# A change to a kernel

A Trainium2 kernel in raw Bass. Each change is traced through the code before it is run; then its result is given, and at the end why.

## The inputs

From the reference program:

~~~python
kernel_name = 'mk_sandwich_d2_jaxref_r8_2873a3'
~~~

The reference program's inputs, by name, type and shape:

~~~text
L0_attn_X: float32 [8, 256, 128]
L0_attn_Wq: float32 [128, 1024]
L0_attn_Wk: float32 [128, 256]
L0_attn_Wv: float32 [128, 256]
L0_attn_Wpost: float32 [1024, 128]
L0_ffn_router_w: float32 [128, 16]
L0_ffn_router_b: float32 [16]
L0_ffn_w1: float32 [16, 128, 256]
L0_ffn_b1: float32 [16, 256]
L0_ffn_w2: float32 [16, 256, 128]
L0_ffn_b2: float32 [16, 128]
L1_attn_ln_w: float32 [4, 128]
L1_attn_ln_b: float32 [4, 128]
L1_attn_in_w: float32 [4, 128, 644]
L1_attn_conv_w: float32 [4, 4, 384]
L1_attn_conv_b: float32 [4, 384]
L1_attn_dt_bias: float32 [4, 4]
L1_attn_A_log: float32 [4, 4]
L1_attn_Dp: float32 [4, 4]
L1_attn_norm_w: float32 [4, 256]
L1_attn_out_w: float32 [4, 256, 128]
L1_ffn_g1: float32 [128]
L1_ffn_be1: float32 [128]
L1_ffn_mix_w: float32 [128, 128]
L1_ffn_mix_b: float32 [128]
L1_ffn_g2: float32 [128]
L1_ffn_be2: float32 [128]
L1_ffn_router_w: float32 [128, 8]
L1_ffn_w1: float32 [8, 128, 512]
L1_ffn_b1: float32 [8, 512]
L1_ffn_w2: float32 [8, 512, 128]
L1_ffn_b2: float32 [8, 128]
~~~

## The kernel

This version passes the check below. Parts that the changes do not touch are left out, as marked.

~~~python
from contextlib import ExitStack
import concourse.bass as bass
from concourse import mybir
F32 = mybir.dt.float32
F32R = mybir.dt.float32r
ALU = mybir.AluOpType
ACT = mybir.ActivationFunctionType
AX = mybir.AxisListType
P = 128
EPS = 1e-5
def wait(eng, sem, value):
    if isinstance(value, int) and value <= 0:
        return
    eng.wait_ge(sem, value)
def rolled(eng, times, body):
    body(0)
    if times > 1:
        with eng.Fori(1, times) as i:
            body(i)
def chain(eng, sem, start=0):
    count = [start]
    def link(ins):
        count[0] += 1
        ins.then_inc(sem, 1)
        eng.wait_ge(sem, count[0])
    link.count = count
    return link
class Memory:
# ... lines 29 to 37 left out
    def sb(self, name, shape, dt=F32):
        return self.tensors.enter_context(self.nc.sbuf_tensor(name, shape, dt))
    def sem(self, name):
        if self.sems is None:
            return self.ctx.enter_context(self.nc.semaphore(name))
        self.sems.append(self.nc.alloc_semaphore(name=name))
        return self.sems[-1]
def layer_norm_stats(v, mem, name, src, ready=lambda t: None):
    bn, merged = mem.sem(name + "_bn"), mem.sem(name + "_merged")
    for half in range(2):
        tiles = range(8 * half, 8 * half + 8)
        for t in tiles:
            ready(t)
            v.bn_stats(mem.stats[:, t, :], src(t)).then_inc(bn, 1)
        v.wait_ge(bn, 8 * half + 8)
        for t in tiles:
            v.bn_aggr(mem.mv[:, t, :], mem.stats[:, t, :]).then_inc(merged, 1)
        v.wait_ge(merged, 8 * half + 8)
        v.tensor_scalar(mem.var[:, 8 * half:8 * half + 8], mem.mv[:, 8 * half:8 * half + 8, 1], EPS, None,
                        ALU.add).then_inc(mem.var_ready, 1)
def layer_norm_power(g, mem, rstd_ready):
    for half in range(2):
        cols = slice(8 * half, 8 * half + 8)
        g.wait_ge(mem.var_ready, half + 1)
        g.tensor_tensor(mem.rstd[:, cols], mem.var[:, cols], mem.neg_half[:, cols], ALU.pow).then_inc(rstd_ready, 1)
def attention(nc, mem, x_all, w):
    NB, TPB = 8, 2
    NT = NB * TPB
    G, W, E = 4, 4, 64
# ... lines 67 to 131 stand in the diff
    O = ps[:, 6, 0:256].rearrange("p (w e) -> p w e", w=W)
# ... lines 133 to 138 stand in the diff
    names = "qk_mm q_sb k_sb s_mm max_ready p_ready t_mm pT_act pT_dve o_mm r_ready a_ready aT_mm aT_sb"
    s = {n: mem.sem("a1_" + n) for n in names.split()}
    with nc.Block() as block:
        def steps(eng, emit, lag):
            def body(b):
                for j in range(STEPS):
                    def back(l, j=j):
                        if j >= l:
                            return b * STEPS + (j - l), j - l, b
                        if isinstance(b, int) and b == 0:
                            return None
                        return b * STEPS + (j - l), j - l + STEPS, b - 1
                    emit(back, (b, j))
# ... lines 152 to 158 left out
                        return None
                    return NB * STEPS + j - l, STEPS + j - l, NB - 1
                emit(back, None)
        @block.tensor
# ... lines 163 to 170 stand in the diff
                if st == 0:
                    last = pe.matmul(Kp, w["Wkk"][:, g, :, :].rearrange("p r e -> p (r e)"),
                                     nT[:, bass.ds(b * 256, 256)], start=True, stop=True)
                last.then_inc(s["qk_mm"], 1)
            def emit(back, here):
                now = back(0)
                if now:
                    k, j, b = now
                    if j + 1 < STEPS:
# ... lines 180 to 192 stand in the diff
                    pe.wait_ge(s["pT_act"], k2 + 1)
                    pe.wait_ge(s["pT_dve"], k2 + 1)
                    wait(pe, s["aT_sb"], k2)
                    for h in range(W):
                        for tt in range(TPB):
                            last = pe.matmul(O[:, h, :], pT[:, j2 % 2, tt, h, :],
                                             V[:, b2 * TPB + tt, j2 // 2, :], start=(tt == 0), stop=(tt == 1))
# ... lines 200 to 218 left out
        def _(a):
            def emit(back, here):
# ... lines 221 to 230 left out
                if back(1):
# ... lines 232 to 234 left out
                    a.copy(pT[:, j1 % 2, 0, :, :], T[:, 0, :, :]).then_inc(s["pT_act"], 1)
            steps(a, emit, 1)
        @block.vector
        def _(v):
            def copies(k, j, b):
# ... lines 240 to 248 stand in the diff
                    v.wait_ge(s["s_mm"], k + 1)
                    wait(v, s["p_ready"], k - 1)
                    v.tensor_reduce(nm[:, j % 2, :], S[:, j % 2, :, :], AX.X, ALU.max,
# ... lines 252 to 256 left out
                if back(2):
# ... lines 258 to 264 left out
                    v.tensor_tensor(At[:, j2 % 2, :].rearrange("p (w e) -> p w e", w=W), O,
                                    rden[:].rearrange("p (w o) -> p w o", o=1).broadcast_to([P, W, E]),
                                    ALU.mult).then_inc(s["a_ready"], 1)
# ... lines 268 to 272 left out
                if back(2):
                    v.wait_ge(s["aT_mm"], k2 + 1)
                    g, st = j2 // 2, j2 % 2
                    v.tensor_copy(AT[:, 2 * g:2 * g + 2, bass.ds(b2 * 256 + st * P, P)], ATp).then_inc(s["aT_sb"], 1)
            copies(0, 0, 0)
            steps(v, emit, 2)
    CH = NT // 4
    PTs = mem.stage_c
    r_all = mem.tokens_a
    n = {k: mem.sem("a2_" + k) for k in "p_mm p_sb pt_mm n_sb r_sb".split()}
# ... lines 283 to 320 stand in the diff
    mem.var_ready = mem.sem(name + "_var")
    def add(eng, q):
        eng.wait_ge(norm_step, 4 * q + 4)
        part = slice(4 * q, 4 * q + 4)
        return eng.tensor_tensor(x_all[:, part, :], x_all[:, part, :], r_all[:, part, :], ALU.add).then_inc(x_step, 1)
    with nc.Block() as block:
        @block.vector
        def _(v):
            layer_norm_stats(v, mem, name, lambda t: r_all[:, t, :])
            for t in range(16):
                v.wait_ge(rstd_ready, t // 8 + 1)
                v.tensor_scalar(r_all[:, t, :], r_all[:, t, :], mem.mv[:, t, 0:1], mem.rstd[:, t:t + 1],
                                ALU.subtract, ALU.mult).then_inc(norm_step, 1)
            for q in (2, 3):
                add(v, q)
            v.wait_ge(x_step, 4)
        @block.gpsimd
        def _(g):
            layer_norm_power(g, mem, rstd_ready)
            for q in (0, 1):
# ... lines 341 to 361 stand in the diff
                v.tensor_tensor(parts[1][:, group(g)], nT[:, group(g)], parts[0][:, group(g)].bitcast(F32),
                                ALU.subtract).then_inc(low_sb, 1)
            for g in range(GROUPS):
                v.wait_ge(rstd_ready, g // 2 + 1)
                wait(v, nT_mm, g - 1)
                for u in range(4):
                    t = 4 * g + u
                    v.tensor_scalar(ntile[:, g % 2, u, :], x_all[:, t, :], mem.mv[:, t, 0:1], mem.rstd[:, t:t + 1],
                                    ALU.subtract, ALU.mult).then_inc(n_ready, 1)
                if parts and g:
                    low(g - 1)
            if parts:
                low(GROUPS - 1)
                v.wait_ge(low_sb, GROUPS)
            if add_to is not None:
                for g in range(GROUPS):
                    v.wait_ge(l_mm, g + 1)
                    tiles = add_to[:, 4 * g:4 * g + 4, :].rearrange("p t d -> p (t d)")
                    v.tensor_tensor(tiles, tiles, results[:, group(g)], ALU.add).then_inc(sum_sb, 1)
                v.wait_ge(sum_sb, GROUPS)
        @block.gpsimd
        def _(g):
            layer_norm_power(g, mem, rstd_ready)
        @block.tensor
        def _(pe):
# ... lines 387 to 395 stand in the diff
            for g in range(GROUPS):
                pe.wait_ge(n_ready, 4 * g + 4)
                wait(pe, nT_sb, g - 1)
                if parts:
                    wait(pe, high_sb, g - 1)
                for u in range(4):
                    last = pe.transpose(ps[:, g % 2, u * P:(u + 1) * P], ntile[:, g % 2, u, :], ident[:])
                last.then_inc(nT_mm, 1)
                if g:
                    product(g - 1)
            product(GROUPS - 1)
        @block.scalar
        def _(a):
            def copied(dst, g, done):
                if pre is None:
# ... lines 411 to 421 stand in the diff
    N = NT * experts
    def tile3(x):
        return x[:, 0:N].rearrange("p (t e) -> p t e", e=experts)
    def over_experts(x):
        return x.rearrange("p (t o) -> p t o", o=1).broadcast_to([P, NT, experts])
    L, above, equal, seen, gates = (tile3(x) for x in (mem.r_logits, mem.r_above, mem.r_equal, mem.r_seen, mem.gates))
    best = mem.best
    small = mem.r_small
    centred, exp_ready, gates_ready = (mem.sem(name + "_" + s) for s in ("centred", "exp_ready", "gates_ready"))
    cT_mm, cT_sb, b_mm, acc_ready = (mem.sem(name + "_" + s) for s in ("cT_mm", "cT_sb", "b_mm", "acc_ready"))
    best_ready = mem.sem(name + "_best")
    cT = mem.gatesT
    with nc.Block() as block:
        @block.vector
        def _(v):
            link = chain(v, mem.sem(name + "_route_step"))
# ... lines 438 to 443 left out
            for t in range(NT):
                v.max(best[:, t, :], L[:, t, :]).then_inc(best_ready, 1)
            v.wait_ge(best_ready, NT)
# ... lines 447 to 458 left out
            v.wait_ge(exp_ready, 1)
# ... lines 460 to 463 left out
            v.tensor_tensor(gates, gates, over_experts(small[:, 3, :]), ALU.mult).then_inc(gates_ready, 1)
        @block.scalar
        def _(a):
            a.wait_ge(centred, 1)
            a.activation(mem.r_exp[:, 0:N], mem.r_exp[:, 0:N], ACT.Exp).then_inc(exp_ready, 1)
            for q in range(4):
                a.wait_ge(cT_mm, q + 1)
                a.copy(cT[0:experts, q * 512:(q + 1) * 512], ps[0:experts, 3 + q % 2, :]).then_inc(cT_sb, 1)
            for q in range(4):
                a.wait_ge(b_mm, q + 1)
                a.copy(acc[:, 4 * q:4 * q + 4, :].rearrange("p t d -> p (t d)"), ps[:, 5 + q % 2, :]).then_inc(acc_ready, 1)
        @block.tensor
        def _(pe):
            pe.wait_ge(gates_ready, 1)
            for q in range(4):
                wait(pe, cT_sb, q - 1)
                for u in range(4):
                    last = pe.transpose(ps[0:experts, 3 + q % 2, u * P:(u + 1) * P], gates[:, 4 * q + u, :], ident[:])
                last.then_inc(cT_mm, 1)
            for q in range(4):
                pe.wait_ge(cT_sb, q + 1)
                wait(pe, acc_ready, q - 1)
                for u in range(4):
                    t = 4 * q + u
# ... lines 488 to 494 stand in the diff
    ps = mem.ps
    W1, W2, Hs = mem.W1, mem.W2, mem.hidden
    H = ps[:, 0:4, :].rearrange("p (s h) t -> p s h t", s=2)
    Y = ps[:, 4:6, :]
    w_in = [mem.sem(f"{name}_w_in{u}") for u in range(2)]
    h_mm, h_sb, y_mm, acc_done = (mem.sem(name + "_" + s) for s in ("h_mm", "h_sb", "y_mm", "acc_done"))
    w_split = mem.sem(name + "_w_split")
    bias, bias_ready = mem.bias, mem.sem(name + "_bias_ready")
    with nc.Block() as block:
        def steps(eng, emit):
            def body(i):
                for u in range(2):
                    for c in range(CH):
                        k = i * (2 * CH) + (u * CH + c)
                        if u == 0 and c == 0:
                            back = None if isinstance(i, int) and i == 0 else (k - 1, i - 1, 1, CH - 1)
                        else:
                            back = (k - 1, i, u if c else u - 1, c - 1 if c else CH - 1)
                        emit((k, i, u, c), back)
# ... lines 514 to 519 left out
        def _(sp):
            def body(i):
                for u in range(2):
                    wait(sp, y_mm, (i - 1) * (2 * CH) + (u + 1) * CH)
                    sp.dma_start(W1[:, u, :], w1[i, u, :, :] if isinstance(i, int) else w1[bass.ds(i, 1), u, :, :].rearrange("a p f -> p (a f)")).then_inc(w_in[u], 16)
                    w2v = w2[i, u, :, :].rearrange("(h p) d -> p h d", p=P) if isinstance(i, int) else \
                        w2[bass.ds(i, 1), u, :, :].rearrange("a (h p) d -> p (a h) d", p=P)
                    sp.dma_start(W2[:, u, :, :], w2v).then_inc(w_in[u], 16)
            rolled(sp, ROUNDS, body)
# ... lines 529 to 553 left out
        def _(a):
            def emit(now, back):
                if now:
                    k, i, u, c = now
                    a.wait_ge(h_mm, k + 1)
                    wait(a, y_mm, k - 1)
                    a.wait_ge(bias_ready, i * 2 + (u + 1))
                    for h in range(HALF):
                        last = a.activation(Hs[:, c % 2, h, :], H[:, c % 2, h, :], func,
                                            bias=bias[:, u, h:h + 1])
                    last.then_inc(h_sb, 1)
            steps(a, emit)
        @block.vector
        def _(v):
            def split(i, u):
# ... lines 569 to 571 left out
                v.tensor_tensor(W1l[:, u, :], W1[:, u, :], W1h[:, u, :].bitcast(F32), ALU.subtract).then_inc(w_split, 1)
            def copy_bias(i, u):
                v.tensor_copy(bias[:, u, :], b1T[:, bass.ds(i * 4 + u * 2, 2)]).then_inc(bias_ready, 1)
            def emit(now, back):
                if back:
# ... lines 577 to 579 left out
                    for t in range(4):
                        tok = 4 * c + t
                        last = v.scalar_tensor_tensor(out=acc[:, tok, :], in0=Y[:, c % 2, t * P:(t + 1) * P],
                                                      scalar=gate_of(tok, i, u), in1=acc[:, tok, :],
                                                      op0=ALU.mult, op1=ALU.add)
                    last.then_inc(acc_done, 1)
                    if c == 0 and not (isinstance(i, int) and i == ROUNDS - 1 and u == 1):
# ... lines 587 to 592 stand in the diff
            steps(v, emit)
def add_tokens(nc, mem, name, tokens, more):
    done = mem.sem(name + "_done")
    with nc.Block() as block:
        @block.vector
        def _(v):
            for q in range(4):
                part = slice(4 * q, 4 * q + 4)
                v.tensor_tensor(tokens[:, part, :], tokens[:, part, :], more[:, part, :], ALU.add).then_inc(done, 1)
            v.wait_ge(done, 4)
LOG1P = (0.9999999954, -0.4999990399, 0.3333000404, -0.2495455887, 0.1967811726, -0.153118631,
         0.1061426468, -0.05706420072, 0.0199071609, -0.003256378468)
C_DTB, C_A, C_DP, C_CW, C_CB, C_LNW, C_LNB = 0, 4, 8, 12, 24, 27, 28
C_ALL = 32
class Steps:
    def __init__(self, eng, sem, per):
        self.eng, self.sem, self.per = eng, sem, per
    def at(self, turn):
        self.turn, self.j = turn, 0
    def link(self, ins):
        self.mark(ins)
        self.join()
    def mark(self, ins):
        self.j += 1
        assert self.j <= self.per
        ins.then_inc(self.sem, 1)
    def join(self):
# ... lines 620 to 644 stand in the diff
                g.memset(m[:], 1.0).then_inc(mask_step, 1)
            g.memset(mem.eps4[:], 4 * EPS).then_inc(mask_step, 1)
            g.wait_ge(mask_step, 3)
            g.affine_select(out=mem.upto[:], in_=mem.upto[:], pattern=[[1, P]], compare_op=ALU.is_ge, fill=0.0,
                            base=0, channel_multiplier=-1).then_inc(masks, 1)
# ... lines 650 to 672 stand in the diff
    ps, ident = mem.ps, mem.ident
    xnp, dtp = ps[:, 0, :], ps[:, 0, 0:4 * Q]
    Xp = [ps[:, 1, :], ps[:, 2, :], ps[:, 1, :]]
# ... lines 676 to 681 left out
    tab, in_all, out_all = mem.layers, mem.in_all, mem.out_all
# ... lines 683 to 692 left out
    def schedule(eng, norm, front, tile, late):
# ... lines 694 to 698 left out
        def body(i):
# ... lines 700 to 731 left out
    with nc.Block() as block:
        @block.tensor
        def _(pe):
# ... lines 735 to 766 left out
            def tile(back):
# ... lines 768 to 786 left out
                if back(0):
                    k, q, u, M, i = back(0)
                    tok = slice(q * P, (q + 1) * P)
# ... lines 790 to 800 left out
                if back(0):
                    k, q, u, M, i = back(0)
                    tok = slice(q * P, (q + 1) * P)
# ... lines 804 to 898 left out
        def _(v):
# ... lines 900 to 918 left out
                    v.tensor_scalar(m.veps[:], m.mv[:, :, 1], EPS, None, ALU.add).then_inc(s["var_ready"], 1)
# ... lines 920 to 926 left out
            def front(M, i, u, piece):
                lc = m.lc[:, u, :]
                l = i // 2
                def conv(c):
                    v.wait_ge(s["x_sb"], M * 3 + (c + 1))
                    xc = m.xc[:, c, :].rearrange("p (b t) -> p b t", b=2)
                    for tap in range(3):
                        ins = v.scalar_tensor_tensor(out=xc, in0=mem.xp[:, c, :, tap:tap + 256],
# ... lines 935 to 1013 left out
            def late(back):
                if back(2):
# ... lines 1016 to 1018 left out
                    tok = (i % 2) * 8 + (u * 4 + q)
# ... lines 1020 to 1024 left out
        def _(g):
# ... lines 1026 to 1035 left out
                    g.tensor_tensor(m.rstd[:], m.veps[:], mem.neg_half[:, 0:Q], ALU.pow).then_inc(s["rstd_ready"], 1)
# ... lines 1037 to 1039 left out
            def tile(back):
                if back(1):
# ... lines 1042 to 1044 left out
                    g.tensor_tensor(m.y2[:, q % 2, :], m.y1[:, q % 2, :], m.g[:, u, q, :], ALU.mult).then_inc(s["y2_ready"], 1)
                if back(0):
# ... lines 1047 to 1051 left out
                    g.tensor_tensor(heads(m.dtx[:, q % 2, :]), heads(m.xB[:, q % 2, 0:256]), over(m.sp[:, u, q, :], 64),
                                    ALU.mult).then_inc(s["dtx_ready"], 1)
                    if q % 2 == 0:
# ... lines 1055 to 1057 left out
                        g.tensor_tensor(heads(m.dtxw[:]), heads(m.dtx[:, q % 2, :]), over(m.ec[:, q % 2, 4:8], 64),
                                        ALU.mult).then_inc(s["dtxw_ready"], 1)
# ... lines 1060 to 1066 left out
                if back(0):
# ... lines 1068 to 1070 left out
                    g.tensor_tensor(heads(m.y0[:, q % 2, :]), heads(m.xB[:, q % 2, 0:256]),
                                    over(m.Dp[:, u, :], 64), ALU.mult).then_inc(s["y0_ready"], 1)
            schedule(g, norm, front, tile, lambda back: None)
def normalise(nc, mem, name, src, dst):
    rstd_ready, done = mem.sem(name + "_rstd"), mem.sem(name + "_done")
    mem.var_ready = mem.sem(name + "_var")
    with nc.Block() as block:
        @block.vector
        def _(v):
            layer_norm_stats(v, mem, name, lambda t: src[:, t, :])
            for t in range(16):
                v.wait_ge(rstd_ready, t // 8 + 1)
                v.tensor_scalar(dst[:, t, :], src[:, t, :], mem.mv[:, t, 0:1], mem.rstd[:, t:t + 1],
                                ALU.subtract, ALU.mult).then_inc(done, 1)
            v.wait_ge(done, 16)
        @block.gpsimd
        def _(g):
            layer_norm_power(g, mem, rstd_ready)
# ... lines 1089 to 1091 left out
    mem.hidden = mem.sb(name + "_hidden", [P, 2, 2, 512])
    mem.W1h, mem.W1l = mem.sb(name + "_W1h", [P, 2, 256], F32R), mem.sb(name + "_W1l", [P, 2, 256], F32R)
    return mem.sb(name + "_high", [P, 2048], F32R), mem.sb(name + "_low", [P, 2048], F32R)
def program(nc, t, out):
    with ExitStack() as ctx:
        mem = Memory(nc, ctx)
        NT = 16
        x_all = mem.sb("x_all", [P, NT, P])
        mem.ps = ctx.enter_context(nc.psum_tensor("ps", [P, 8, 512], F32))
        mem.big_a = mem.sb("big_a", [P, 2048])
        mem.tokens_b = mem.sb("tokens_b", [P, NT, P])
        mem.tokens_a = mem.sb("tokens_a", [P, NT, P])
        mem.ident = mem.sb("ident", [P, P])
# ... lines 1105 to 1111 stand in the diff
        mem.best, mem.r_small, mem.gatesT = mem.sb("best", [P, NT, 8]), mem.sb("r_small", [P, 4, NT]), mem.sb("gatesT", [16, NT * P])
        mem.keep = {e: mem.sb(f"keep{e}", [P, NT * e]) for e in (16, 8)}
        mem.layers, mem.layer_rows = mem.sb("layers", [P, 4, C_ALL]), mem.sb("layer_rows", [P, 3, 4, 4])
        mem.in_all, mem.out_all = mem.sb("in_all", [P, 4, 644]), mem.sb("out_all", [P, 8, P])
        mem.upto, mem.after, mem.eps4 = mem.sb("upto", [P, P]), mem.sb("after", [P, P]), mem.sb("eps4", [P, 1])
        mem.xp = mem.sb("xp", [P, 3, 2, 259])
        mem.W1, mem.W2 = mem.sb("W1", [P, 2, 256]), mem.sb("W2", [P, 2, 2, P])
        mem.bias = mem.sb("bias", [P, 2, 2])
        w["router0"], w["router1"] = mem.sb("router0", [P, 16]), mem.sb("router1", [P, 8])
        w["mix_w"], w["mix_b"], w["ones"] = mem.sb("mix_w", [P, P]), mem.sb("mix_b", [1, P]), mem.sb("ones", [1, P])
        w["rb0"] = mem.sb("rb0", [P, 16])
# ... lines 1123 to 1131 stand in the diff
        mem.phase()
        w["Wq"] = mem.sb("Wq", [P, 1024])
# ... lines 1134 to 1141 stand in the diff
        mem.big_b, mem.big_c = mem.sb("big_b", [P, 8 * 2048]), mem.sb("big_c", [P, 4096])
        vector_rows, at = [], {}
        place = [0, 0]
        def vector(name, tile, src):
# ... lines 1146 to 1154 left out
        vector("conv_b", 1, t["L1_attn_conv_b"].rearrange("l (c p) -> (l c) p", p=P))
        vector("ln_w", 1, t["L1_attn_ln_w"])
        vector("ln_b", 1, t["L1_attn_ln_b"])
        vector("norm_w", 1, t["L1_attn_norm_w"].rearrange("l (c p) -> (l c) p", p=P))
        b1_at = [0, 32]
        vec_in_n = 16 * (len(vector_rows) + 7)
# ... lines 1161 to 1167 stand in the diff
                    sp.dma_start(w["Wkk"][:, :, r, :], wk).then_inc(w["attn_in"], 16)
                sp.dma_start(w["Wq"][:], t["L0_attn_Wq"]).then_inc(w["attn_in"], 16)
                sp.dma_start(w["Wpost"][:], t["L0_attn_Wpost"].rearrange("(c p) d -> p c d", p=P)).then_inc(w["attn_in"], 16)
                sp.wait_ge(rows_zero, 2)
                for tile, at, src in vector_rows:
                    n = src.shape[0]
                    sp.dma_start(rows[tile][at:at + n, :], src).then_inc(mem.vec_in, 16)
                sp.dma_start(w["router0"][:], t["L0_ffn_router_w"]).then_inc(mem.vec_in, 16)
                sp.dma_start(w["router1"][:], t["L1_ffn_router_w"]).then_inc(mem.vec_in, 16)
                sp.dma_start(w["rb0"][:], t["L0_ffn_router_b"].rearrange("(o e) -> o e", o=1).broadcast_to([P, 16])).then_inc(mem.vec_in, 16)
                sp.dma_start(w["b2_0"][:], t["L0_ffn_b2"]).then_inc(mem.vec_in, 16)
# ... lines 1179 to 1195 stand in the diff
                    v.memset(rows[i][:], 0.0).then_inc(rows_zero, 1)
                v.memset(w["ones"][:], 1.0)
                for e in (16, 8):
                    v.memset(mem.keep[e][:], 1.0).then_inc(keep_zero, 1)
                v.wait_ge(keep_zero, 2)
                for e in (16, 8):
                    v.memset(mem.keep[e][:].rearrange("p (t e) -> p t e", e=e)[:, :, 0:1], 0.0).then_inc(keep_zero, 1)
                v.wait_ge(keep_zero, 4)
            @block.gpsimd
            def _(g):
                g.memset(mem.neg_half[:], -0.5)
                g.memset(mem.ident[:], 0.0).then_inc(ident_zero, 1)
                g.wait_ge(ident_zero, 1)
                g.affine_select(out=mem.ident[:], in_=mem.ident[:], pattern=[[-1, P]], compare_op=ALU.not_equal,
                                fill=1.0, base=0, channel_multiplier=1).then_inc(mem.consts_ready, 1)
        attention(nc, mem, x_all, w)
# ... lines 1212 to 1227 stand in the diff
        mem.m = m = Buffers()
        m.lc = mem.sb("m_lc", [P, 2, C_ALL])
        m.Dp = mem.sb("m_Dp", [P, 2, 4])
        m.Wx = mem.sb("m_Wx", [P, 2, 384])
        m.stats = mem.sb("m_stats", [P, 4, 6])
        m.mv = mem.sb("m_mv", [P, 4, 2])
        m.veps = mem.sb("m_veps", [P, 4])
        m.rstd = mem.sb("m_rstd", [P, 4])
# ... lines 1236 to 1247 left out
        m.sp = mem.sb("m_sp", [P, 2, 4, 4])
        m.a = mem.sb("m_a", [P, 2, 4, 4])
        m.am = mem.sb("m_am", [P, 2, 4, P])
        m.E = mem.sb("m_E", [P, 2, 512])
# ... lines 1252 to 1272 left out
        parts = mixture_buffers(mem, "f")
# ... lines 1274 to 1289 left out
            def _(sp):
                sp.dma_start(out.rearrange("b (t p) d -> p (b t) d", p=P), x_all[:]).then_inc(out_done, 16)
                sp.wait_ge(out_done, 16)
# ... lines 1293 to 1314 left out
~~~

## The check

Each version is built for the chip and then run in the instruction-level simulator with its race detector on. The run must end, and the outputs must be finite and agree with the reference within bounds. A version can fail by a data race, a semaphore race, a deadlock, NaN or inf, wrong values, a read of memory that it has not written, or a refusal by the build. The simulator fills memory that was never written with NaN and refuses most reads of bytes that still belong to an earlier tile.

## Change 1, to the kernel above

~~~diff
--- before.py
+++ after.py
@@ -67,65 +67,12 @@
     ps = mem.ps
     nT = mem.big_a[:, 0:NT * P]
     AT = mem.big_b[:].rearrange("p (c t) -> p c t", c=8)
-    V = mem.big_c[:, 0:NT * G * E].rearrange("p (t g e) -> p t g e", t=NT, g=G)
+    V = mem.big_c[:].rearrange("p (t g e) -> p t g e", t=NT, g=G)
     ident = mem.ident
     rstd = mem.rstd[:]
-    var_ready, rstd_ready = mem.sem("a0_var_ready"), mem.sem("a0_rstd_ready")
-    mem.var_ready = var_ready
-    n_ready, nT_mm, nT_sb, v_mm, v_sb = (mem.sem("a0_" + s) for s in ("n_ready", "nT_mm", "nT_sb", "v_mm", "v_sb"))
-    ntile = mem.stage_a[:, :, 0, :]
-    nTtile = mem.stage_b
-    with nc.Block() as block:
-        @block.vector
-        def _(v):
-            v.wait_ge(mem.x_in, 16)
-            layer_norm_stats(v, mem, "a0", lambda t: x_all[:, t, :])
-            v.wait_ge(rstd_ready, 2)
-            def body(i):
-                for u in range(2):
-                    t = i * 2 + u
-                    wait(v, nT_mm, t - 1)
-                    v.tensor_scalar(ntile[:, u, :], x_all[:, t, :], mem.mv[:, bass.ds(t, 1), 0], rstd[:, bass.ds(t, 1)],
-                                    ALU.subtract, ALU.mult).then_inc(n_ready, 1)
-            rolled(v, NT // 2, body)
-        @block.gpsimd
-        def _(g):
-            g.wait_ge(mem.consts_ready, 1)
-            layer_norm_power(g, mem, rstd_ready)
-        @block.tensor
-        def _(pe):
-            pe.wait_ge(mem.consts_ready, 1)
-            pe.wait_ge(w["attn_in"], w["attn_in_n"])
-            def v_matmul(t, u):
-                pe.wait_ge(nT_sb, 2 * t + 2)
-                wait(pe, v_sb, t - 1)
-                pe.matmul(ps[:, 2 + u, 0:G * E], nTtile[:, u, :], w["Wv"][:], start=True, stop=True).then_inc(v_mm, 1)
-            def body(i):
-                for u in range(2):
-                    t = i * 2 + u
-                    pe.wait_ge(n_ready, t + 1)
-                    wait(pe, nT_sb, 2 * t - 2)
-                    pe.transpose(ps[:, u, 0:P], ntile[:, u, :], ident[:]).then_inc(nT_mm, 1)
-                    if u > 0 or not isinstance(i, int):
-                        v_matmul(t - 1, 1 - u)
-            rolled(pe, NT // 2, body)
-            v_matmul(NT - 1, 1)
-        @block.scalar
-        def _(a):
-            def v_copy(t, u):
-                a.wait_ge(v_mm, t + 1)
-                a.copy(V[:, t, :, :].rearrange("p g e -> p (g e)"), ps[:, 2 + u, 0:G * E]).then_inc(v_sb, 1)
-            def body(i):
-                for u in range(2):
-                    t = i * 2 + u
-                    a.wait_ge(nT_mm, t + 1)
-                    wait(a, v_mm, t - 1)
-                    a.copy(nTtile[:, u, :], ps[:, u, 0:P]).then_inc(nT_sb, 1)
-                    a.copy(nT[:, bass.ts(t, P)], ps[:, u, 0:P]).then_inc(nT_sb, 1)
-                    if u > 0 or not isinstance(i, int):
-                        v_copy(t - 1, 1 - u)
-            rolled(a, NT // 2, body)
-            v_copy(NT - 1, 1)
+    normalised_transposes(nc, mem, "a0", x_all, nT, None, G * E, [(None, w["Wv"][:])], w["attn_in"], w["attn_in_n"],
+                          to=mem.big_c,
+                          x_in=mem.x_in)
     STEPS = G * TPB
     S = ps[:, 0:4, :].rearrange("p b (w t) -> p (b w) t", t=256).rearrange("p (s w) t -> p s w t", s=2)
     T = ps[:, 4:6, :].rearrange("p b (w s) -> p b w s", w=W)
@@ -133,6 +80,7 @@
     ATp = ps[:, 6, 256:512].rearrange("p (c s) -> p c s", c=2)
     Qp, Kp = ps[:, 7, 0:256].rearrange("p (c s) -> p c s", c=2), ps[:, 7, 256:512]
     Q, K = mem.Q, mem.K
+    Ql, Kl = mem.Ql, mem.Kl
     pr, pT = mem.probs, mem.probsT
     At = mem.Atile
     nm, den, rden = mem.nm, mem.den, mem.rden
@@ -163,8 +111,8 @@
         def _(pe):
             def project(k, j, b):
                 g, st = j // 2, j % 2
-                wait(pe, s["q_sb"], k)
-                wait(pe, s["k_sb"], b * G + (j + 1) // 2)
+                wait(pe, s["q_sb"], 2 * k)
+                wait(pe, s["k_sb"], b * (2 * G) + (j + 1) // 2 * 2)
                 for c in range(2):
                     last = pe.matmul(Qp[:, c, :], w["Wq"][:, (g * 2 + c) * P:(g * 2 + c + 1) * P],
                                      nT[:, bass.ds(b * 256 + st * P, P)], start=True, stop=True)
@@ -180,13 +128,17 @@
                         project(k + 1, j + 1, b)
                     elif not (isinstance(b, int) and b == NB - 1):
                         project(k + 1, 0, b + 1)
-                    pe.wait_ge(s["q_sb"], k + 1)
-                    pe.wait_ge(s["k_sb"], b * G + (j // 2 + 1))
+                    pe.wait_ge(s["q_sb"], 2 * k + 2)
+                    pe.wait_ge(s["k_sb"], b * (2 * G) + (j // 2 + 1) * 2)
                     wait(pe, s["p_ready"], k - 1)
                     for h in range(W):
                         o, c = 64 * (h % 2), h // 2
-                        last = pe.matmul(S[:, j % 2, 2 * (h % 2) + c, :], Q[o:o + 64, j % 2, c, :], K[o:o + 64, (j // 2) % 2, :],
-                                         start=True, stop=True)
+                        scores = S[:, j % 2, 2 * (h % 2) + c, :]
+                        qh, ql = (x[o:o + 64, j % 2, c, :] for x in (Q, Ql))
+                        kh, kl = (x[o:o + 64, (j // 2) % 2, :] for x in (K, Kl))
+                        pe.matmul(scores, qh, kh, start=True, stop=False)
+                        pe.matmul(scores, ql, kh, start=False, stop=False)
+                        last = pe.matmul(scores, qh, kl, start=False, stop=True)
                     last.then_inc(s["s_mm"], 1)
                 if back(2):
                     k2, j2, b2 = back(2)
@@ -240,9 +192,15 @@
                 wait(v, s["s_mm"], k - 1)
                 v.wait_ge(s["qk_mm"], k + 1)
                 v.tensor_copy(Q[:, j % 2, :, :], Qp).then_inc(s["q_sb"], 1)
+                v.wait_ge(s["q_sb"], 2 * k + 1)
+                v.tensor_tensor(Ql[:, j % 2, :, :], Qp, Q[:, j % 2, :, :].bitcast(F32), ALU.subtract).then_inc(s["q_sb"], 1)
                 if j % 2 == 0:
                     wait(v, s["s_mm"], k - 2)
-                    v.tensor_scalar(K[:, (j // 2) % 2, :], Kp, E ** -0.5, None, ALU.mult).then_inc(s["k_sb"], 1)
+                    Kh = K[:, (j // 2) % 2, :]
+                    v.tensor_scalar(Kh, Kp, E ** -0.5, None, ALU.mult).then_inc(s["k_sb"], 1)
+                    v.wait_ge(s["k_sb"], b * (2 * G) + (j // 2 * 2 + 1))
+                    v.scalar_tensor_tensor(out=Kl[:, (j // 2) % 2, :], in0=Kp, scalar=E ** -0.5, in1=Kh.bitcast(F32),
+                                           op0=ALU.mult, op1=ALU.subtract).then_inc(s["k_sb"], 1)
             def emit(back, here):
                 if back(0):
                     k, j, b = back(0)
@@ -283,38 +241,38 @@
     with nc.Block() as block:
         @block.tensor
         def _(pe):
-            def body(c):
+            def transposes(c):
+                pe.wait_ge(n["p_sb"], c + 1)
+                wait(pe, n["r_sb"], c - 1)
+                for u in range(4):
+                    last = pe.transpose(ps[:, 2 + c % 2, u * P:(u + 1) * P], PTs[:, c % 2, u * P:(u + 1) * P], ident[:])
+                last.then_inc(n["pt_mm"], 1)
+            for c in range(CH):
+                wait(pe, n["p_sb"], c - 1)
                 for h in range(8):
-                    last = pe.matmul(ps[:, 0, :], w["Wpost"][:, h, :], AT[:, h, bass.ds(c * 512, 512)],
+                    last = pe.matmul(ps[:, c % 2, :], w["Wpost"][:, h, :], AT[:, h, c * 512:(c + 1) * 512],
                                      start=(h == 0), stop=(h == 7))
                 last.then_inc(n["p_mm"], 1)
-                pe.wait_ge(n["p_sb"], c + 1)
-                wait(pe, n["r_sb"], c * 4)
-                for u in range(4):
-                    last = pe.transpose(ps[:, 1 + u, 0:P], PTs[:, u * P:(u + 1) * P], ident[:])
-                last.then_inc(n["pt_mm"], 1)
-            rolled(pe, CH, body)
+                if c:
+                    transposes(c - 1)
+            transposes(CH - 1)
         @block.scalar
         def _(a):
-            def body(c):
+            for c in range(CH):
                 a.wait_ge(n["p_mm"], c + 1)
-                wait(a, n["pt_mm"], c)
-                a.copy(PTs[:], ps[:, 0, :]).then_inc(n["p_sb"], 1)
-            rolled(a, CH, body)
+                wait(a, n["pt_mm"], c - 1)
+                a.copy(PTs[:, c % 2, :], ps[:, c % 2, :]).then_inc(n["p_sb"], 1)
         @block.vector
         def _(v):
-            def body(c):
-                for u in range(4):
-                    t = c * 4 + u
-                    v.tensor_scalar(r_all[:, t, :], x_all[:, t, :], mem.mv[:, bass.ds(t, 1), 0], rstd[:, bass.ds(t, 1)],
-                                    ALU.subtract, ALU.mult).then_inc(n["n_sb"], 1)
+            for t in range(NT):
+                v.tensor_scalar(r_all[:, t, :], x_all[:, t, :], mem.mv[:, t, 0:1], rstd[:, t:t + 1],
+                                ALU.subtract, ALU.mult).then_inc(n["n_sb"], 1)
+            v.wait_ge(n["n_sb"], NT)
+            for c in range(CH):
                 v.wait_ge(n["pt_mm"], c + 1)
-                v.wait_ge(n["n_sb"], c * 4 + 4)
-                for u in range(4):
-                    t = c * 4 + u
-                    v.tensor_tensor(r_all[:, t, :], r_all[:, t, :], ps[:, 1 + u, 0:P], ALU.add).then_inc(n["r_sb"], 1)
-            rolled(v, CH, body)
-            v.wait_ge(n["r_sb"], NT)
+                tiles = r_all[:, 4 * c:4 * c + 4, :].rearrange("p t d -> p (t d)")
+                v.tensor_tensor(tiles, tiles, ps[:, 2 + c % 2, :], ALU.add).then_inc(n["r_sb"], 1)
+            v.wait_ge(n["r_sb"], CH)
     add_layer_norm(nc, mem, "a3", r_all, x_all)
 def add_layer_norm(nc, mem, name, r_all, x_all):
     rstd_ready, norm_step, x_step = mem.sem(name + "_rstd"), mem.sem(name + "_norm"), mem.sem(name + "_x")
@@ -341,21 +299,26 @@
                 add(g, q)
             g.wait_ge(x_step, 4)
 def normalised_transposes(nc, mem, name, x_all, nT, parts, width, products, weights_in, weights_n, pre=None,
-                          add_to=None):
+                          add_to=None, to=None, x_in=None):
     GROUPS = 4
     ps, ident = mem.ps, mem.ident
     mem.var_ready = mem.sem(name + "_var_ready")
     rstd_ready = mem.sem(name + "_rstd_ready")
-    n_ready, nT_mm, nT_sb, high_sb, low_sb, l_mm, sum_sb = (
-        mem.sem(name + "_" + s) for s in ("n_ready", "nT_mm", "nT_sb", "high_sb", "low_sb", "l_mm", "sum_sb"))
+    n_ready, nT_mm, nT_sb, high_sb, low_sb, l_mm, sum_sb, copy_sb = (
+        mem.sem(name + "_" + s) for s in ("n_ready", "nT_mm", "nT_sb", "high_sb", "low_sb", "l_mm", "sum_sb", "copy_sb"))
     ntile = mem.stage_a
     results = ps[:, 2:6, :].rearrange("p b t -> p (b t)")
+    rounds = max(1, 16 * width // 2048)
+    assert rounds <= 2
     def group(g):
         return slice(g * 512, (g + 1) * 512)
     with nc.Block() as block:
         @block.vector
         def _(v):
-            layer_norm_stats(v, mem, name, lambda t: x_all[:, t, :])
+            def arrived(t):
+                if x_in and t % 4 == 0:
+                    v.wait_ge(x_in[t // 4], 16)
+            layer_norm_stats(v, mem, name, lambda t: x_all[:, t, :], arrived)
             def low(g):
                 v.wait_ge(nT_sb, g + 1)
                 v.wait_ge(high_sb, g + 1)
@@ -387,9 +350,12 @@
             pe.wait_ge(weights_in, weights_n)
             def product(g):
                 pe.wait_ge(nT_sb, g + 1)
+                if rounds > 1:
+                    wait(pe, copy_sb, g - 1)
                 for t in range(4 * g, 4 * g + 4):
                     for j, (still, moving) in enumerate(products):
-                        last = pe.matmul(results[:, t * width:(t + 1) * width],
+                        at = t * width % 2048
+                        last = pe.matmul(results[:, at:at + width],
                                          nT[:, t * P:(t + 1) * P] if still is None else still,
                                          moving, start=(j == 0), stop=(j == len(products) - 1))
                 last.then_inc(l_mm, 1)
@@ -411,11 +377,19 @@
                     a.copy(dst, ps[:, g % 2, :]).then_inc(done, 1)
                 else:
                     a.activation(dst, ps[:, g % 2, :], ACT.Identity, bias=pre[1], scale=pre[0]).then_inc(done, 1)
+            def results_out(g):
+                n = 4 * width
+                a.wait_ge(l_mm, g + 1)
+                a.copy(to[:, g * n:(g + 1) * n], results[:, g * n % 2048:g * n % 2048 + n]).then_inc(copy_sb, 1)
             for g in range(GROUPS):
                 a.wait_ge(nT_mm, g + 1)
                 copied(nT[:, group(g)], g, nT_sb)
                 if parts:
                     copied(parts[0][:, group(g)], g, high_sb)
+                if to is not None and g:
+                    results_out(g - 1)
+            if to is not None:
+                results_out(GROUPS - 1)
 def route(nc, mem, name, experts, top, normalised, bias, b2, acc):
     NT = 16
     ps, ident = mem.ps, mem.ident
@@ -488,7 +462,7 @@
                     last = pe.matmul(ps[:, 5 + q % 2, u * P:(u + 1) * P], cT[0:experts, t * P:(t + 1) * P], b2,
                                      start=True, stop=True)
                 last.then_inc(b_mm, 1)
-def mixture(nc, mem, name, parts, acc, w1, w2, b1T, gate_of, func):
+def mixture(nc, mem, name, parts, acc, w1, w2, b1T, gate_of, func, first=None):
     ROUNDS, CH, HALF = 8, 4, 2
     xh, xl = parts
     W1h, W1l = mem.W1h, mem.W1l
@@ -587,6 +561,8 @@
                         split(i + u, 1 - u)
                     if c == CH - 1:
                         copy_bias(i + 1, u)
+            if first:
+                first(v)
             split(0, 0)
             for u in range(2):
                 copy_bias(0, u)
@@ -620,25 +596,29 @@
         self.eng.wait_ge(self.sem, self.turn * self.per + self.j)
     def end(self):
         assert self.j == self.per, (self.j, self.per)
-def mamba_constants(nc, mem, t, cols, at):
-    L = 4
-    tab, in_all, out_all = mem.layers, mem.in_all, mem.out_all
-    zeroed, loaded, step, mask_step = (mem.sem("mc_" + s) for s in ("zeroed", "loaded", "step", "mask_step"))
-    exp_ready, masks = mem.sem("mc_exp"), mem.sem("mc_masks")
-    raw = mem.layer_rows
+def layers_in(sp, mem, t, loaded):
+    for i, name in enumerate(("dt_bias", "A_log", "Dp")):
+        sp.dma_start(mem.layer_rows[:, i, :, :], t["L1_attn_" + name].rearrange("(o l) h -> o l h", o=1).broadcast_to(
+            [P, 4, 4])).then_inc(loaded, 16)
+    sp.dma_start(mem.in_all[:], t["L1_attn_in_w"].rearrange("l d e -> d l e")).then_inc(loaded, 16)
+    sp.dma_start(mem.out_all[:], t["L1_attn_out_w"].rearrange("l (c p) d -> p (l c) d", p=P)).then_inc(loaded, 16)
+def columns_and_masks(nc, mem, rows, cols, vec_in_n):
+    exp_ready, masks, mask_step = mem.sem("mc_exp"), mem.sem("mc_masks"), mem.sem("mc_mask_step")
+    vec_mm, vec_sb = mem.sem("vec_mm"), mem.sem("vec_sb")
     with nc.Block() as block:
-        @block.sync
-        def _(sp):
-            for i, name in enumerate(("dt_bias", "A_log", "Dp")):
-                sp.dma_start(raw[:, i, :, :], t["L1_attn_" + name].rearrange("(o l) h -> o l h", o=1).broadcast_to(
-                    [P, L, 4])).then_inc(loaded, 16)
-            sp.dma_start(in_all[:], t["L1_attn_in_w"].rearrange("l d e -> d l e")).then_inc(loaded, 16)
-            sp.dma_start(out_all[:], t["L1_attn_out_w"].rearrange("l (c p) d -> p (l c) d", p=P)).then_inc(loaded, 16)
-            sp.wait_ge(loaded, 5 * 16)
+        @block.tensor
+        def _(pe):
+            pe.wait_ge(mem.vec_in, vec_in_n)
+            for i in range(2):
+                pe.transpose(mem.ps[:, i, 0:P], rows[i][:], mem.ident[:]).then_inc(vec_mm, 1)
         @block.scalar
         def _(a):
-            a.wait_ge(loaded, 5 * 16)
-            a.activation(raw[:, 1, :, :], raw[:, 1, :, :], ACT.Exp).then_inc(exp_ready, 1)
+            for i in range(2):
+                a.wait_ge(vec_mm, i + 1)
+                a.copy(cols[i][:], mem.ps[:, i, 0:P]).then_inc(vec_sb, 1)
+            a.wait_ge(mem.layers_loaded, 5 * 16)
+            a.activation(mem.layer_rows[:, 1, :, :], mem.layer_rows[:, 1, :, :], ACT.Exp).then_inc(exp_ready, 1)
+            a.wait_ge(exp_ready, 1)
         @block.gpsimd
         def _(g):
             for m in (mem.upto, mem.after):
@@ -650,23 +630,21 @@
             g.affine_select(out=mem.after[:], in_=mem.after[:], pattern=[[-1, P]], compare_op=ALU.is_gt, fill=0.0,
                             base=0, channel_multiplier=1).then_inc(masks, 1)
             g.wait_ge(masks, 2)
-        @block.vector
-        def _(v):
-            link = chain(v, step)
-            v.wait_ge(mem.vec_sb, 2)
-            link(v.memset(tab[:], 0.0))
-            link(v.memset(mem.xp[:], 0.0))
-            link(v.tensor_scalar(tab[:, :, C_CW:C_CW + 12], at["conv_w"].rearrange("p (l k) -> p l k", l=L), 0.5, None, ALU.mult))
-            link(v.tensor_scalar(tab[:, :, C_CB:C_CB + 3], at["conv_b"].rearrange("p (l k) -> p l k", l=L), 0.5, None, ALU.mult))
-            link(v.tensor_copy(tab[:, :, C_LNW], at["ln_w"]))
-            link(v.tensor_copy(tab[:, :, C_LNB], at["ln_b"]))
-            v.wait_ge(loaded, 5 * 16)
-            link(v.tensor_copy(tab[:, :, C_DTB:C_DTB + 4], raw[:, 0, :, :]))
-            link(v.tensor_copy(tab[:, :, C_DP:C_DP + 4], raw[:, 2, :, :]))
-            v.wait_ge(exp_ready, 1)
-            link(v.tensor_scalar(tab[:, :, C_A:C_A + 4], raw[:, 1, :, :], -1.0, None, ALU.mult))
-            for c in range(2 * L):
-                link(v.tensor_scalar(out_all[:, c, :], out_all[:, c, :], at["norm_w"][:, c:c + 1], None, ALU.mult))
+def mamba_constants(v, mem, at):
+    L = 4
+    tab, out_all, raw = mem.layers, mem.out_all, mem.layer_rows
+    link = chain(v, mem.sem("mc_step"))
+    link(v.memset(tab[:], 0.0))
+    link(v.memset(mem.xp[:], 0.0))
+    link(v.tensor_scalar(tab[:, :, C_CW:C_CW + 12], at["conv_w"].rearrange("p (l k) -> p l k", l=L), 0.5, None, ALU.mult))
+    link(v.tensor_scalar(tab[:, :, C_CB:C_CB + 3], at["conv_b"].rearrange("p (l k) -> p l k", l=L), 0.5, None, ALU.mult))
+    link(v.tensor_copy(tab[:, :, C_LNW], at["ln_w"]))
+    link(v.tensor_copy(tab[:, :, C_LNB], at["ln_b"]))
+    link(v.tensor_copy(tab[:, :, C_DTB:C_DTB + 4], raw[:, 0, :, :]))
+    link(v.tensor_copy(tab[:, :, C_DP:C_DP + 4], raw[:, 2, :, :]))
+    link(v.tensor_scalar(tab[:, :, C_A:C_A + 4], raw[:, 1, :, :], -1.0, None, ALU.mult))
+    for c in range(2 * L):
+        link(v.tensor_scalar(out_all[:, c, :], out_all[:, c, :], at["norm_w"][:, c:c + 1], None, ALU.mult))
 def mamba(nc, mem, xm):
     UNITS, Q = 16, 4
     IN = 644
@@ -1105,7 +1083,7 @@
         mem.neg_half = mem.sb("neg_half", [P, NT])
         mem.stats = mem.sb("stats", [P, NT, 6])
         mem.mv, mem.var, mem.rstd = mem.sb("mv", [P, NT, 2]), mem.sb("var", [P, NT]), mem.sb("rstd", [P, NT])
-        mem.stage_a, mem.stage_b = mem.sb("stage_a", [P, 2, 4, P]), mem.sb("stage_b", [P, 2, P])
+        mem.stage_a = mem.sb("stage_a", [P, 2, 4, P])
         w = {}
         mem.r_logits, mem.r_above, mem.r_equal, mem.r_seen, mem.r_exp, mem.gates = (
             mem.sb(n, [P, 256]) for n in ("r_logits", "r_above", "r_equal", "r_seen", "r_exp", "gates"))
@@ -1123,9 +1101,9 @@
         w["b2_0"], w["b2_1"] = mem.sb("b2_0", [16, P]), mem.sb("b2_1", [8, P])
         rows = [mem.sb(f"rows{i}", [P, P]) for i in range(2)]
         cols = [mem.sb(f"cols{i}", [P, P]) for i in range(2)]
-        mem.vec_in, mem.vec_mm, mem.vec_sb = mem.sem("vec_in"), mem.sem("vec_mm"), mem.sem("vec_sb")
+        mem.vec_in, mem.layers_loaded = mem.sem("vec_in"), mem.sem("layers_loaded")
         rows_zero, keep_zero = mem.sem("rows_zero"), mem.sem("keep_zero")
-        mem.x_in, mem.consts_ready = mem.sem("x_in"), mem.sem("consts_ready")
+        mem.x_in, mem.consts_ready = [mem.sem(f"x_in{g}") for g in range(4)], mem.sem("consts_ready")
         w["attn_in"], w["attn_in_n"] = mem.sem("attn_in"), 5 * 16
         ident_zero = mem.sem("ident_zero")
         out_done = mem.sem("out_done")
@@ -1134,8 +1112,9 @@
         w["Wkk"] = mem.sb("Wkk", [P, 4, 2, 64])
         w["Wv"] = mem.sb("Wv", [P, 256])
         w["Wpost"] = mem.sb("Wpost", [P, 8, P])
-        mem.stage_c = mem.sb("stage_c", [P, 512])
-        mem.Q, mem.K = mem.sb("Q", [P, 2, 2, P]), mem.sb("K", [P, 2, 256])
+        mem.stage_c = mem.sb("stage_c", [P, 2, 512])
+        mem.Q, mem.K = mem.sb("Q", [P, 2, 2, P], F32R), mem.sb("K", [P, 2, 256], F32R)
+        mem.Ql, mem.Kl = mem.sb("Ql", [P, 2, 2, P], F32R), mem.sb("Kl", [P, 2, 256], F32R)
         mem.probs, mem.probsT = mem.sb("probs", [P, 2, 4, 256]), mem.sb("probsT", [P, 2, 2, 4, P])
         mem.Atile = mem.sb("Atile", [P, 2, 256])
         mem.nm, mem.den, mem.rden = mem.sb("nm", [P, 2, 4]), mem.sb("den", [P, 2, 4]), mem.sb("rden", [P, 4])
@@ -1161,7 +1140,9 @@
         with nc.Block() as block:
             @block.sync
             def _(sp):
-                sp.dma_start(x_all[:], t["L0_attn_X"].rearrange("b (t p) d -> p (b t) d", p=P)).then_inc(mem.x_in, 16)
+                x = t["L0_attn_X"].rearrange("b (t p) d -> p (b t) d", p=P)
+                for g in range(4):
+                    sp.dma_start(x_all[:, 4 * g:4 * g + 4, :], x[:, 4 * g:4 * g + 4, :]).then_inc(mem.x_in[g], 16)
                 sp.dma_start(w["Wv"][:], t["L0_attn_Wv"]).then_inc(w["attn_in"], 16)
                 wk = t["L0_attn_Wk"].rearrange("d (g e) -> d g e", g=4)
                 for r in range(2):
@@ -1179,17 +1160,7 @@
                 sp.dma_start(w["mix_w"][:], t["L1_ffn_mix_w"]).then_inc(mem.vec_in, 16)
                 sp.dma_start(w["mix_b"][:], t["L1_ffn_mix_b"].rearrange("(o d) -> o d", o=1)).then_inc(mem.vec_in, 16)
                 sp.dma_start(w["b2_1"][:], t["L1_ffn_b2"]).then_inc(mem.vec_in, 16)
-            @block.tensor
-            def _(pe):
-                pe.wait_ge(mem.consts_ready, 1)
-                pe.wait_ge(mem.vec_in, vec_in_n)
-                for i in range(2):
-                    pe.transpose(mem.ps[:, i, 0:P], rows[i][:], mem.ident[:]).then_inc(mem.vec_mm, 1)
-            @block.scalar
-            def _(a):
-                for i in range(2):
-                    a.wait_ge(mem.vec_mm, i + 1)
-                    a.copy(cols[i][:], mem.ps[:, i, 0:P]).then_inc(mem.vec_sb, 1)
+                layers_in(sp, mem, t, mem.layers_loaded)
             @block.vector
             def _(v):
                 for i in range(2):
@@ -1212,16 +1183,17 @@
         mem.end_phase()
         nT, acc = mem.big_a[:], mem.tokens_a
         mem.phase()
+        columns_and_masks(nc, mem, rows, cols, vec_in_n)
         parts = mixture_buffers(mem, "e")
         normalised_transposes(nc, mem, "e0", x_all, nT, parts, 16, [(None, w["router0"][:])], mem.vec_in, vec_in_n)
         route(nc, mem, "e1", 16, 4, True, w["rb0"][:], w["b2_0"][:], acc)
         gates0 = mem.gates[:, 0:NT * 16]
         mixture(nc, mem, "e2", parts, acc, t["L0_ffn_w1"].rearrange("(i u) h f -> i u h f", u=2),
                 t["L0_ffn_w2"].rearrange("(i u) f h -> i u f h", u=2), cols[0][:, b1_at[0]:b1_at[0] + 36],
-                lambda tok, i, u: gates0[:, bass.ds(i * 2 + (tok * 16 + u), 1)], ACT.Gelu)
+                lambda tok, i, u: gates0[:, bass.ds(i * 2 + (tok * 16 + u), 1)], ACT.Gelu,
+                first=lambda v: mamba_constants(v, mem, at))
         add_layer_norm(nc, mem, "e3", acc, x_all)
         mem.end_phase()
-        mamba_constants(nc, mem, t, cols, at)
         xm = mem.tokens_a
         normalise(nc, mem, "m0", x_all, xm)
         mem.phase()
~~~

### Trace

1. The diff, in order.
   - attention: V becomes `mem.big_c[:]`. The hand-written a0 block becomes `normalised_transposes(..., to=mem.big_c, x_in=mem.x_in)`.
   - `Ql`, `Kl` appear, with doubled `q_sb`/`k_sb` counts and three score matmuls.
   - The vector engine writes high and low halves of Q and K.
   - Post-projection is double-buffered over banks 0/1 and 2/3 and `stage_c`.
   - `normalised_transposes` gains `copy_sb`, `rounds`, `arrived` and `results_out`.
   - mixture gains `first`. `mamba_constants` splits into `layers_in`, `columns_and_masks` and a vector-only part.
   - Buffers: `stage_b` goes, `stage_c` doubles, Q/K become F32R. `x_in` becomes four semaphores.
   - The init block loses its PE and ACT parts.

2. V shape: 16·4·64 = 4096, the whole width of `big_c` [P, 4096]. Equal to the old slice.

3. Removed waits: `g.wait_ge(mem.consts_ready, 1)` and `pe.wait_ge(mem.consts_ready, 1)`. The new PE body begins with `pe.wait_ge(weights_in, weights_n)`. Can a transpose read `ident` before the `affine_select` lands? PE waits `n_ready` ≥ 4; those vector writes wait `rstd_ready` ≥ 1; that increment comes from a Pool `tensor_tensor` queued after the `affine_select`. The Trainium skill's GPSIMD page lets one core start the next instruction while others still work, but each core takes instructions in order and completion needs all eight. So the pow completing implies the `affine_select` did. The kept code also treats a block's end as ordering completed work: the last `aT_sb` copy is read as AT in the next block with no wait there. `neg_half` is written before `g.wait_ge(ident_zero, 1)` on the same queue. Closed both ways.

4. x arrival: four DMAs each increment their own `x_in[g]` by 16. `arrived(t)` waits at t = 0, 4, 8, 12, before `bn_stats` of that tile. The later `tensor_scalar` reads of x_all are on the same queue after all four waits. No `x_in[g]` semaphore is shared by two transfers in flight.

5. a0 products: width 256, rounds = 4096//2048 = 2, so the assert holds.
   - g=0: at = 0, 256, 512, 768 (banks 2, 3). g=1: 1024..1792 (banks 4, 5). g=2 returns to banks 2, 3 and waits `copy_sb` ≥ 1, the copy of g=0. g=3 waits 2.
   - Two 256-column results share a bank, each a single start/stop matmul, so clearing bits loses nothing.
   - `results_out(3)` reads results[1024:2048] into `to[3072:4096]`, after `l_mm` ≥ 4.
   - Does ACT read a bank PE writes? While `results_out(0)` reads 2, 3, PE may write transposes in 0/1 or product 1 in 4/5. Disjoint.

6. a0 deadlock test. PE: transposes g, product g-1. ACT: copy g, `results_out(g-1)`. Product(2) needs `nT_sb` 3 and `copy_sb` 1; `results_out(0)` ran in ACT trip 1. Product(3) needs `copy_sb` 2, given in trip 2. For e0 width 16 gives rounds 1, so that path keeps its former waits. With parts None no `low` or `high_sb` wait is issued.

7. Q counts: vector step k increments `q_sb` at the copy (2k+1), waits 2k+1, then writes Ql (2k+2).
   - k=0: PE's project(1) waits q_sb ≥ 2, so Qp has been read twice before it is overwritten. S(0) waits 2.
   - k=63: S waits 128, the total.
   - Slot reuse of Q and Ql is guarded by `s_mm` ≥ k-1, the finish of step k-2.

8. K counts: 8 per b. At j=0, b=1 the self-wait is 9 after the first write, and Kl makes 10. project at j=1 waits 8+2 = 10, so Kp is fully read before PE writes Qp in the shared bank 7. At j=2 it waits 8+2 = 10, the same group. project(k+1, 0, b+1) waits (b+1)·8, the whole previous batch. S at j=7 waits 8b+8. K slot reuse waits `s_mm` ≥ k-2, covering steps k-4 and k-3. The dynamic form `2 * k` resembles the removed code's `2 * t + 2`.

9. Operands: Ql takes Qp from PSUM and Q from SBUF; Kl takes Kp and Kh. One PSUM input each, as the Trainium skill's PSUM page requires. Outputs are SBUF F32R, the form W1l already uses. Scores: lhsT [64,128], rhs [64,256], both F32R. Heads with o=0 land in bank 2(j%2) and o=64 in the next, so the two row tiles use different banks. Each three-matmul group ends before the next start in its bank. The dropped ql·kl term is second order.

10. Post-projection: c=2 matmuls into bank 0 wait `p_sb` ≥ 1. transposes(2) into bank 2 wait `p_sb` ≥ 3 and `r_sb` ≥ 1, now one increment per chunk. ACT rewrites PTs slot 0 at c=2 after `pt_mm` ≥ 1. The vector engine waits `n_sb` = 16, then adds per chunk after `pt_mm` c+1, and ends on `r_sb` 4. PE c=1 precedes transposes(0), which needs `p_sb` 1 from ACT: no cycle.

11. Constants: `layers_in` issues 3+1+1 = 5 DMAs, and ACT in `columns_and_masks` waits 80, then `exp_ready`. The vector reads of `layer_rows`, `out_all` and `cols` occur blocks later, in mixture. `rows` is guarded by `vec_in` at the unchanged full count. `cols` was formerly produced earlier, but its readers (`copy_bias`, `first` and the `pre` of f1 and f3) follow the new block. `first(v)` chains each write on `mc_step`, and only the vector engine touches tab, xp and out_all there. `at` in the lambda is the outer dict; the loop variable of that name is local to the sync function.

12. Space, attention phase, bytes per partition. Persistent: x_all, big_a and two tokens buffers 32768; ident and statistics 1216; stage_a 4096; routing 6144; best, r_small, gatesT 8960; keep 1536; layers and rows 704; in_all and out_all 14400; masks about 1056; xp 6216; W1, W2 4096; bias, routers, mix, ones, rb0 about 1728; b2 1024; rows and cols 2048. About 85992. Phase: weights 11264, stage_c and four Q/K buffers 12288, probs and probsT 16384, Atile and small 2128, big_b and big_c 81920: 123984. Sum 209976, against about 212992 (208 KiB) on the SBUF page. It fits by about 3 KB.

13. Forecast: no fault stands. The riskiest access is PE's reuse of results banks 2 and 3 at g=2, closed by `wait(pe, copy_sb, g - 1)`. The thin SBUF margin and 64-row F32R matmuls leave a small risk of a refusal.

Verdict before the run: it passes the check (chance of passing: 84 in 100).

### Result

The version passed the check.

## Why change 1 passed

A near version failed with a data race:

~~~text
RaceCondition: Single-core race (core 0)
READ(x_all) without proper synchronization with prior op WRITE(x_all) that updates x_in to 16, but this READ only waited on x_in >= 0. The prior op is SDMA packets on HWDGE queue of SP (qSPDynamicHW) engines 0,1,2,3,4,5,6,7,8,9,10,11,12,13,14,15 (#0 on engine 0).
Prior Instruction I-52 :  SP DMACopy out=[dt.float32@x_all_set:[[2048, 128], [128, 16], [1, 128]]] in=[dt.float32@in_L0_attn_X_dram_set:[[512, 32], [16384, 16], [1, 512]]] queue=qSPDynamicHW mode=Copy oob_is_err=True cce_op=AluOpType.bypass single_packet=False dst_dge_shape=(262144, 4, 512, 16, 1048576, 32, 0, 1) ant_dge_precooked=False  update:S[x_in]+=16
[cut]
~~~

From that version to this one:

~~~diff
--- before.py
+++ after.py
@@ -72,5 +72,6 @@
     rstd = mem.rstd[:]
     normalised_transposes(nc, mem, "a0", x_all, nT, None, G * E, [(None, w["Wv"][:])], w["attn_in"], w["attn_in_n"],
-                          to=mem.big_c)
+                          to=mem.big_c,
+                          x_in=mem.x_in)
     STEPS = G * TPB
     S = ps[:, 0:4, :].rearrange("p b (w t) -> p (b w) t", t=256).rearrange("p (s w) t -> p s w t", s=2)
@@ -299,5 +300,5 @@
             g.wait_ge(x_step, 4)
 def normalised_transposes(nc, mem, name, x_all, nT, parts, width, products, weights_in, weights_n, pre=None,
-                          add_to=None, to=None):
+                          add_to=None, to=None, x_in=None):
     GROUPS = 4
     ps, ident = mem.ps, mem.ident
@@ -315,5 +316,8 @@
         @block.vector
         def _(v):
-            layer_norm_stats(v, mem, name, lambda t: x_all[:, t, :])
+            def arrived(t):
+                if x_in and t % 4 == 0:
+                    v.wait_ge(x_in[t // 4], 16)
+            layer_norm_stats(v, mem, name, lambda t: x_all[:, t, :], arrived)
             def low(g):
                 v.wait_ge(nT_sb, g + 1)
@@ -1100,5 +1104,5 @@
         mem.vec_in, mem.layers_loaded = mem.sem("vec_in"), mem.sem("layers_loaded")
         rows_zero, keep_zero = mem.sem("rows_zero"), mem.sem("keep_zero")
-        mem.x_in, mem.consts_ready = mem.sem("x_in"), mem.sem("consts_ready")
+        mem.x_in, mem.consts_ready = [mem.sem(f"x_in{g}") for g in range(4)], mem.sem("consts_ready")
         w["attn_in"], w["attn_in_n"] = mem.sem("attn_in"), 5 * 16
         ident_zero = mem.sem("ident_zero")
@@ -1137,5 +1141,7 @@
             @block.sync
             def _(sp):
-                sp.dma_start(x_all[:], t["L0_attn_X"].rearrange("b (t p) d -> p (b t) d", p=P)).then_inc(mem.x_in, 16)
+                x = t["L0_attn_X"].rearrange("b (t p) d -> p (b t) d", p=P)
+                for g in range(4):
+                    sp.dma_start(x_all[:, 4 * g:4 * g + 4, :], x[:, 4 * g:4 * g + 4, :]).then_inc(mem.x_in[g], 16)
                 sp.dma_start(w["Wv"][:], t["L0_attn_Wv"]).then_inc(w["attn_in"], 16)
                 wk = t["L0_attn_Wk"].rearrange("d (g e) -> d g e", g=4)
~~~

The place most easily broken is the first read of `x_all`. The change deletes the a0 block, and `v.wait_ge(mem.x_in, 16)` goes with it; the shared `normalised_transposes` had no wait for the load. The passing version restores it: `arrived(t)` runs `v.wait_ge(x_in[t // 4], 16)` at t = 0, 4, 8 and 12, before the `bn_stats` of that tile. Four transfers each raise their own semaphore by 16, so each wait needs one transfer's full count. All later vector reads of `x_all` in that block follow the four waits on the same queue.

The near version called the helper without `x_in` and loaded `x_all` in one DMA. Its message names a READ of `x_all` that "only waited on x_in >= 0" against the SP DMACopy I-52, which updates `x_in` by 16. The reading instruction is cut; it is likely the first `bn_stats`. The block boundary did not order that transfer.

The deciding rule is in the message and in the Trainium skill's DMA page: data has landed only at the full increment. Four semaphores rather than one matter too, since that page says two transfers in flight on one semaphore can fill each other's count.

The trace in hindsight. The forecast was right. Step 4 decided it: it found the four waits ahead of the `bn_stats` reads and one semaphore per transfer. Step 13 ranked another place as riskiest, the reuse of banks 2 and 3, which is indeed closed by `wait(pe, copy_sb, g - 1)`. Step 3 lists "Removed waits" as the two on `consts_ready` only; the deleted block also held `v.wait_ge(mem.x_in, 16)`, which step 4 replaces without naming. Step 12's total, 209976, counts buffers whose allocations are all printed, with a few terms rounded; the build's acceptance settles the doubt over space. The pass also settles the doubt over the 64-row F32R matmuls for the build and simulator; a chip run is not run.

To carry over. When a hand-written block is replaced by a call to a shared helper, list every wait deleted with the block and find where the new path waits for each DMA's full count before the first read, with one semaphore per transfer in flight where a wait needs one transfer's full count.
